# A change to a kernel

A Trainium2 kernel in raw Bass. Each change is traced through the code before it is run; then its result is given, and at the end why.

## The inputs

From the reference program:

~~~python
kernel_name = 'mk_decoder_preln_d1_seqx_r4_a8ff14'
~~~

The reference program's inputs, by name, type and shape:

~~~text
x: float32 [8, 512, 256]
ctx_1024: float32 [8, 512, 256]
L0_attn_Wqkv: float32 [256, 768]
L0_attn_bqkv: float32 [768]
L0_attn_Wln: float32 [256, 256]
L0_attn_bln: float32 [256]
L0_xattn_Wq: float32 [1024, 256]
L0_xattn_bq: float32 [1024]
L0_xattn_Wk: float32 [1024, 256]
L0_xattn_bk: float32 [1024]
L0_xattn_Wv: float32 [1024, 256]
L0_xattn_bv: float32 [1024]
L0_xattn_Wo: float32 [256, 1024]
L0_xattn_bo: float32 [256]
L0_ffn_router_w: float32 [256, 16]
L0_ffn_router_b: float32 [16]
L0_ffn_w1: float32 [16, 256, 512]
L0_ffn_b1: float32 [16, 512]
L0_ffn_w2: float32 [16, 512, 256]
L0_ffn_b2: float32 [16, 256]
~~~

## The kernel

This version passes the check below. Parts that the changes do not touch are left out, as marked.

~~~python
from contextlib import ExitStack
import numpy as np
import concourse.bass as bass
from concourse import mybir
F32 = mybir.dt.float32
F32R = mybir.dt.float32r
BF16 = mybir.dt.bfloat16
I32 = mybir.dt.int32
ACT = mybir.ActivationFunctionType
ALU = mybir.AluOpType
AX = mybir.AxisListType
P = 128
B, S, D = 8, 512, 256
N_TILES = S // P
KC = D // P
H, HD = 16, 64
INNER = H * HD
PAIRS = H // 2
E, TOPK, FF = 16, 4, 512
FC = FF // P
TOKENS = B * S
ALL_TILES = TOKENS // P
ROWS = 256
# ... lines 24 to 30 stand in the diff
PAY = D + 1 + E
PAD_STEP = PAY - D
# ... lines 33 to 38 stand in the diff
    def __init__(self, nc, stack, name, events, step=1):
# ... lines 40 to 46 stand in the diff
        return self.sem
class Waits:
    def __init__(self, engine):
        self.engine, self.passed = engine, {}
    def wait_ge(self, signal, event, when=True):
        if when and self.passed.get(id(signal), 0) < signal.value[event]:
            self.engine.wait_ge(signal.sem, signal.value[event])
            self.passed[id(signal)] = signal.value[event]
class Phase:
    def __init__(self, nc, stack, sems, name):
        self.nc, self.stack, self.sems, self.name = nc, stack, sems, name
    def sb(self, name, shape, dtype=F32):
        return self.stack.enter_context(self.nc.sbuf_tensor(f"{self.name}_{name}", shape, dtype))
    def bank(self, name):
        return self.stack.enter_context(self.nc.psum_tensor(f"{self.name}_{name}", [P, 512], F32))
    def banks(self, name, n):
        return self.stack.enter_context(self.nc.psum_tensor(f"{self.name}_{name}", [P, n, 512], F32))
    def counts(self, name, events):
        return Signal(self.nc, self.sems, f"{self.name}_{name}", events)
    def landed(self, name, events):
        return Signal(self.nc, self.sems, f"{self.name}_{name}", events, 16)
class Ahead:
    def __init__(self, nc, stack, cT0, xT0):
        sb = lambda name, shape, dtype=F32: stack.enter_context(nc.sbuf_tensor(f"ahead_{name}", shape, dtype))
# ... lines 71 to 82 left out
        self.landed_before = sb("landed_before", [1, -(-MOE_TILES // NY) * NY])
class Kept:
    def __init__(self, nc, stack, ahead):
        sb = lambda name, shape, dtype=F32: stack.enter_context(nc.sbuf_tensor(f"kept_{name}", shape, dtype))
# ... lines 87 to 91 left out
class Tables:
    def __init__(self, sb, scr):
        self.scr, self.scr_i, self.of_tile = scr, sb("scr_i", [P, E], I32), sb("of_tile", [P, 7])
    @staticmethod
    def of_part(part):
        return ["one", "up", "tiles_i", "tiles", *(("less",) if part else ()), "cum", "hit", "owner", "hit_tiles", "before",
                *(("some", "first", "behind", "here", "used", "owner_some") if part else ()), "row",
                *(("row_used",) if part else ()), ("meets", 1), ("meets", 2), *(("row_on",) if part else ()), "row_up", "row_at",
                *(("row_past", "row_some") if part else ("limit", "part_first", "part")),
                "owner_out", "row_out", ("landed", 1), ("landed", 2)]
    def count_tiles(self, dve, w, done, part, kept, count):
        one, tiles, cum = (self.scr[:, i, :] for i in range(3))
        mult, add, sub = ALU.mult, ALU.add, ALU.subtract
        dve.memset(one, 1.0).then_inc(done.of("one"), 1)
        dve.tensor_scalar(self.scr_i[:], count[:], float(part * (ROWS - 1)), None, add).then_inc(done.of("up"), 1)
        w.wait_ge(done, "up")
        dve.tensor_scalar(self.scr_i[:], self.scr_i[:], ROWS.bit_length() - 1, None, ALU.arith_shift_right
                          ).then_inc(done.of("tiles_i"), 1)
        w.wait_ge(done, "tiles_i")
        dve.tensor_copy(tiles, self.scr_i[:]).then_inc(done.of("tiles"), 1)
        w.wait_ge(done, "tiles")
        if part == 1:
            dve.tensor_tensor(tiles, tiles, kept.used[:], op=sub).then_inc(done.of("less"), 1)
            w.wait_ge(done, "less")
        dve.tensor_tensor_scan(cum, one, tiles, 0.0, mult, add).then_inc(done.of("cum"), 1)
    def find_owners(self, dve, w, done, part, number, kept):
        one, tiles, cum, hit = (self.scr[:, i, :] for i in range(4))
        owner, before, row, some, meets_1, meets_2, used = (self.of_tile[:, i:i + 1] for i in range(7))
# ... lines 120 to 124 left out
        dve.tensor_tensor(tiles, hit, tiles, op=mult).then_inc(done.of("hit_tiles"), 1)
        w.wait_ge(done, "hit_tiles")
        dve.tensor_reduce(before, tiles, AX.X, add).then_inc(done.of("before"), 1)
        if part == 1:
            behind, here = (self.scr[:, i, :] for i in (4, 5))
            dve.tensor_scalar(some, owner, float(E), None, ALU.is_lt).then_inc(done.of("some"), 1)
            dve.tensor_tensor(behind[:, 0:1], one[:, 0:1], hit[:, 0:1], op=sub).then_inc(done.of("first"), 1)
            dve.tensor_tensor(behind[:, 1:E], hit[:, 0:E - 1], hit[:, 1:E], op=sub).then_inc(done.of("behind"), 1)
            w.wait_ge(done, "behind")
            dve.tensor_tensor(here, behind, kept.used[:], op=mult).then_inc(done.of("here"), 1)
# ... lines 135 to 137 left out
    def find_rows(self, dve, w, done, part, number, kept, count):
        cum = self.scr[:, 2, :]
        owner, before, row, some, meets_1, meets_2, used = (self.of_tile[:, i:i + 1] for i in range(7))
        mult, add, sub = ALU.mult, ALU.add, ALU.subtract
        w.wait_ge(done, "owner_some" if part else "before")
        dve.tensor_tensor(row, number[:], before, op=sub).then_inc(done.of("row"), 1)
# ... lines 144 to 147 left out
        for back, meets in ((1, meets_1), (2, meets_2)):
            dve.tensor_scalar(meets, row, float(back - 1), float(ADD_STEP), ALU.is_le, mult).then_inc(done.of(("meets", back)), 1)
# ... lines 150 to 153 left out
        dve.tensor_scalar(row, row, float(ROWS), None, mult).then_inc(done.of("row_up"), 1)
# ... lines 155 to 157 left out
        if part == 1:
# ... lines 159 to 161 left out
        else:
            dve.tensor_scalar(cum, cum, float(SURE_TILES), None, ALU.min).then_inc(done.of("limit"), 1)
            w.wait_ge(done, "limit")
            dve.tensor_copy(kept.used[:, 0:1], cum[:, 0:1]).then_inc(done.of("part_first"), 1)
            dve.tensor_tensor(kept.used[:, 1:E], cum[:, 1:E], cum[:, 0:E - 1], op=sub).then_inc(done.of("part"), 1)
    def transpose(self, pe, w, done, bank, ident):
        w.wait_ge(done, done.order[-5])
        for i, column in enumerate((0, 2, 4, 5)):
            m = pe.transpose(bank[0:1, i * P:(i + 1) * P], self.of_tile[:, column:column + 1], ident[:])
        return m
    def give_out(self, dve, done, part, bank, ahead, routing):
        first, n = (0, SURE_TILES) if part == 0 else (SURE_TILES, LATE_TILES)
        dve.tensor_copy(routing["owner"][:, first:first + n], bank[0:1, 0:n]).then_inc(done.of("owner_out"), 1)
        dve.tensor_copy(routing["first_row"][:, first:first + n], bank[0:1, P:P + n]).then_inc(done.of("row_out"), 1)
        for back in (1, 2):
            skip = back if part == 0 else 0
            dve.tensor_tensor(routing["landed"][back - 1][:, first + skip:first + n], bank[0:1, (1 + back) * P + skip:(1 + back) * P + n],
                              ahead.landed_before[:, first + skip - back:first + n - back], op=ALU.add
                              ).then_inc(done.of(("landed", back)), 1)
def split3(a, b):
    (ah, al), (bh, bl) = a, b
    return ((al, bh), (ah, bl), (ah, bh))
def f32(ap):
    return ap.bitcast(F32)
def row_of(vector, n):
    return vector.rearrange("(a n) -> a n", a=1).broadcast_to([P, n])
def over_tiles(row, tiles):
    return row.rearrange("p (a c) -> p a c", a=1).broadcast_to([P, tiles, row.shape[1]])
def over_columns(ap, n):
    return ap.rearrange("p (t a) -> p t a", a=1).broadcast_to([P, ap.shape[1], n])
def first_attention(nc, sems, d, x1_dram, W, ahead, routing):
    with ExitStack() as stack:
        p = Phase(nc, stack, sems, "a1")
        sb, signal, landed = p.sb, p.counts, p.landed
# ... lines 196 to 227 left out
        batches, inputs = list(range(B)), list(range(B + 1))
        halves = [(b, u) for b in batches for u in range(2)]
        tiles = [(b, t) for b in batches for t in range(N_TILES)]
# ... lines 231 to 259 left out
        x1_stored = [landed(f"x1_stored{i}", batches[i::2]) for i in range(2)]
# ... lines 261 to 270 left out
        def sync(sp):
# ... lines 272 to 290 left out
            for b in range(B + 1):
# ... lines 292 to 300 left out
                if b == 4:
                    w.wait_ge(x1_stored[0], 0)
                    sp.dma_start(ahead.x1_0[:], x1_dram[0]).then_inc(x1_back.of(0), 16)
# ... lines 304 to 307 left out
                if b >= 1:
                    sp.dma_start(x1_dram[b - 1], x1[(b - 1) % 2][:]).then_inc(x1_stored[(b - 1) % 2].of(b - 1), 16)
        def tensor(pe):
# ... lines 311 to 358 left out
            for b in range(B + 1):
# ... lines 360 to 362 left out
                if done >= 0:
# ... lines 364 to 385 left out
                    w.wait_ge(vl_bias, "sum")
# ... lines 387 to 420 left out
        def scalar(act):
# ... lines 422 to 475 left out
            for b in range(B + 1):
# ... lines 477 to 495 left out
                if k is not None:
# ... lines 497 to 499 left out
                    act.activation(W[name][0][:, c, :], chunk_in, ACT.Copy).then_inc(chunk_hi.of(k), 1)
# ... lines 501 to 518 left out
        def vector(dve):
# ... lines 520 to 550 left out
            def take_vv(b, t):
                w.wait_ge(vl_bias, "sum")
# ... lines 553 to 577 left out
            def weigh_q(b):
# ... lines 579 to 583 left out
                dve.tensor_scalar(r[:], r[:], EPS_NORM, float(S) ** 0.5, ALU.max, mult).then_inc(s4_b.of(b), 1)
# ... lines 585 to 589 left out
            def take_y(b, u):
                w.wait_ge(xb_ev, (b, u))
                w.wait_ge(qf_ev, b)
                w.wait_ge(x1_stored[b % 2], b - 2, b >= 2)
# ... lines 594 to 616 left out
            dve.tensor_reduce(w_mean[:], stage[:, :, 0:512].rearrange("p k (j n) -> p k j n", j=2), AX.X, add
                              ).then_inc(w_mean_of.of("sum"), 1)
            w.wait_ge(w_mean_of, "sum")
# ... lines 620 to 639 left out
            dve.tensor_reduce(b_mean[:], bias[:, 0:512].rearrange("p (j n) -> p j n", j=2), AX.X, add
                              ).then_inc(b_mean_of.of("sum"), 1)
            w.wait_ge(b_mean_of, "sum")
# ... lines 643 to 648 left out
            for b in range(B + 1):
                done = b - 1
                if b < B:
                    for t in range(2):
                        take_qk(b, t)
                    if b == 0:
# ... lines 655 to 660 left out
                        dve.tensor_tensor(bias[:, 768:1024], NB[:, 0:D], bln[:], op=add).then_inc(vl_bias.of("sum"), 1)
# ... lines 662 to 717 left out
        def gpsimd(pool):
# ... lines 719 to 753 left out
            for e_ in range(E):
                pool.memset(ahead.ebase[:, e_:e_ + 1], float(e_ * REGION + 1))
            pool.iota(ahead.number[:], [[0, 1]], base=0, channel_multiplier=1, allow_small_or_imprecise_dtypes=True)
            pool.iota(ahead.region[:], [[REGION, E]], base=0, channel_multiplier=0, allow_small_or_imprecise_dtypes=True)
            for i_ in range(4):
# ... lines 759 to 765 stand in the diff
                if b < B:
                    add_x(b, 0)
                if 1 <= b < B:
# ... lines 769 to 798 left out
PROB_AT = {3: 0, 2: 512, 1: 896, 0: 1152}
# ... lines 800 to 808 left out
OF_LOAD = {e_: i for i, (first, last) in enumerate(LOAD_W2) for e_ in range(first, last)}
W2_ORDER, LOW_W2 = (3, 4, 5, 6, 7, 14, 15, 0, 1, 2, 8, 9, 10, 11, 12, 13), 13
ROUTE = ("logits", "top", "shift")
CHOOSE = ("sum", "inv", "prob", "top8")
MARK = ("guard", "marked", "mask", "mask16")
# ... lines 814 to 820 stand in the diff
    high_w2, low_w2 = ((lambda *mine, step=step: [(step, e_) for e_ in W2_ORDER[slice(*mine)]]) for step in ("high_w2", "low_w2"))
    for n in range(B * PAIRS + 1):
        b, p = divmod(n, PAIRS)
        done, coming = b - 1, b + 1
        turns = [("turn", (n - 1, i)) for i in range(len(TURNS))] if n >= 1 else []
        finish = [("weigh", n - 1), ("keep", n - 1)] if n >= 1 else []
        sent = done if p == 7 else done - 1
# ... lines 828 to 831 left out
        gap, first, middle, second = [], [], [], []
# ... lines 833 to 858 left out
        plan += gap + [("even", (n, 3)), *turns[4:], ("even", (n, 2))]
        plan += [("project_k", n + 1)] if n + 1 < B * PAIRS else []
        plan += first
        plan += [("project_q", n + 1)] if n + 1 < B * PAIRS else []
        plan += [("scores", (n, 1)), ("soften", (n, 1)), *middle, ("even", (n, 1)), *second, *finish, *scatters]
    b, end = B - 1, B * PAIRS - 1
    plan += [*(("scatter", (b - 1, i, end, 1)) for i, _ in SCATTER_AT[1]), ("add_b2", (b - 1, 1)),
# ... lines 866 to 872 stand in the diff
        p = Phase(nc, stack, sems, "xa")
        sb, signal, landed = p.sb, p.counts, p.landed
        plan = attention_plan()
        upper = lambda name, shape: projecting.enter_context(nc.sbuf_tensor(f"xa_{name}", shape, F32R, side="right"))
        oT = tuple(sb(f"oT_{part}", [P, PAIRS // 2, S], F32R) for part in ("hi", "lo"))
        Wo = tuple(sb(f"Wo_{part}", [P, PAIRS, D], F32R) for part in ("hi", "lo"))
# ... lines 879 to 883 left out
        region, landed_before, b2s = ahead.region, ahead.landed_before, ahead.b2s
# ... lines 885 to 902 left out
        tables = Tables(sb, lg)
# ... lines 904 to 917 left out
        batches = list(range(B))
# ... lines 919 to 945 left out
        b2_pe, b2_ev = (signal(n, [(b, u) for b in batches for u in range(2)]) for n in ("b2_pe", "b2_ev"))
        x2_out = landed("x2_out", batches)
        id_set = signal("id_set", batches)
        w2_in, w2_hi = [landed(f"w2_in{i}", [i]) for i in range(len(LOAD_W2))], signal("w2_hi", W2_ORDER)
        x3_pe, x3_ev = signal("x3_pe", blocks), signal("x3_ev", blocks)
        lg_pe, pos_pe, tables_pe = signal("lg_pe", batches), signal("pos_pe", batches), signal("tables_pe", [0])
        r_dve = signal("r_dve", [(at, n) for step, at in plan for n in ROUTING.get(step, ())])
# ... lines 953 to 962 stand in the diff
        for step, at in plan:
            by = {"turn_gates": (gates_ev, at), "add_b2": (b2_ev, at), "transpose_x": (x_lo, at), "project_k": (k_lo, at), "project_q": (q_lo, at),
                  "project_v": (v_ev, at), "turn": (t_ev, at), "weigh": (o_lo, at), "output": (x2_ev, at),
                  "transpose_x3": (x3_ev, at), "route": (r_dve, (at, "logits")), "place": (r_dve, (at, "count")),
                  "tables_turn": (t_dve, ("landed", 2))}.get(step)
# ... lines 968 to 971 left out
        def bank(step, at):
            return work[bank_of[step, at] % len(work)]
        def sync(sp):
            w = Waits(sp)
            for step, at in plan:
                if step == "load":
                    b = at
                    w.wait_ge(x2_ev, (b - 2, 1, 1), b >= 2)
                    w.wait_ge(x1_stored[b % 2], b)
                    sp.dma_start(x1[b % 2][:], x1_dram[b]).then_inc(x1_in[b % 2].of(b), 16)
                    w.wait_ge(c_lo, b - 1, b >= 2)
                    sp.dma_start(ctx32[:], d['ctxT'][b].rearrange("(k p) s -> p k s", p=P)).then_inc(ctx_in.of(b), 16)
                elif step == "add_b2" and at[1] == 1:
                    b = at[0]
                    w.wait_ge(b2_ev, at)
                    sp.dma_start(out[b * S:(b + 1) * S, :].rearrange("(t p) c -> p t c", p=P), x2[:]
                                 ).then_inc(x2_out.of(b), 16)
                elif step == "load_w2":
                    end, (first, last) = B * PAIRS - 1, LOAD_W2[at]
                    w.wait_ge(k_pe, end - PAIRS)
                    w.wait_ge(v_pe, v_tiles[-1])
                    w.wait_ge(k_pe, end, at >= 2)
                    w.wait_ge(s_pe, (end - 1, 1, 1), at >= 3)
                    w.wait_ge(q_pe, end, at >= 4)
                    w.wait_ge(s_pe, (end, (3, 2, 1)[at - 4], 1) if at >= 4 else None, at >= 4)
                    sp.dma_start(f32(W2_lo[:, first * WE:last * WE]).rearrange("p (k n) -> p k n", n=D),
                                 d['w2'][first:last].rearrange("e (k p) n -> p (e k) n", p=P)).then_inc(w2_in[at].of(at), 16)
                elif step == "first_loads":
                    w.wait_ge(pos_pe, B - 2)
                    sp.dma_start(kept.b1T, d['b1T']).then_inc(b1_in.of(0), 16)
# ... lines 1002 to 1008 stand in the diff
                                     ).then_inc(first_in[j].of(j), 16)
                        own = sp.value_load(routing["owner"][0:1, j:j + 1], min_val=0, max_val=E - 1)
# ... lines 1011 to 1013 left out
            for i, load in enumerate(first_in):
                w.wait_ge(load, i % 2)
        def tensor(pe):
# ... lines 1017 to 1022 left out
            for step, at in plan:
# ... lines 1024 to 1164 left out
                elif step == "tables_turn":
                    PJ = work_bank(step, at)
                    tables.transpose(pe, w, t_dve, PJ, ident).then_inc(tables_pe.of(0), 1)
        def scalar(act):
            w = Waits(act)
            act.dma_start(Wo32, d['WoT'].rearrange("(k p) n -> p k n", p=P)).then_inc(Wo_in.of(0), 16)
            for step, at in plan:
# ... lines 1172 to 1220 left out
                elif step == "keep":
                    b, pr = divmod(at, PAIRS)
                    w.wait_ge(pv_pe, (at, 1))
                    before = (b, 0, 1) if pr >= PAIRS // 2 else (b - 1, 1, 1)
                    w.wait_ge(out_pe, before if before in out_pe.value else None, before in out_pe.value)
                    w.wait_ge(x1_stored[0], B - 2)
                    w.wait_ge(x1_stored[1], B - 1)
# ... lines 1228 to 1242 left out
                elif step == "high_w2":
# ... lines 1244 to 1246 left out
                    w.wait_ge(pv_pe, (B * PAIRS - 1, 1), W2_ORDER.index(at) >= 4)
# ... lines 1248 to 1256 left out
        def vector(dve):
            w = Waits(dve)
            def stats_of(n, b, x):
                stats, mv, rstd = norms[n]
                w.wait_ge(ln[n]["norm"], b - 1, b - 1 in ln[n]["norm"].value)
# ... lines 1262 to 1277 left out
            for step, at in plan:
# ... lines 1279 to 1318 left out
                elif step == "even":
# ... lines 1320 to 1324 left out
                    for odd in range(2):
                        for i in ROWS_OF[blk]:
                            part = prob[n % 2][:, odd, PROB_AT[i]:PROB_AT[i] + (i + 1) * P]
                            m = dve.tensor_scalar(part, part, sums[n % 2][:, i, odd:odd + 1], None, ALU.mult)
                    m.then_inc(s_norm.of(at), 1)
                elif step == "output":
# ... lines 1331 to 1333 left out
                    w.wait_ge(x2_out, b - 1, g == 1 and b >= 1)
# ... lines 1335 to 1346 left out
                    dve.tensor_tensor(Wo[1][:], Wo32, f32(Wo[0][:]), op=ALU.subtract).then_inc(Wo_lo.of(0), 1)
                elif step == "find3":
                    w.wait_ge(x2_ev, (at, 1, 1))
# ... lines 1350 to 1356 stand in the diff
                    w.wait_ge(lg_pe, b)
                    dve.tensor_tensor(lg[:], bank(step, at)[:, 0:N_TILES * E].rearrange("p (t e) -> p t e", t=N_TILES),
                                      over_tiles(rb[:], N_TILES), op=ALU.add).then_inc(r_dve.of((b, "logits")), 1)
# ... lines 1360 to 1364 left out
                elif step == "choose":
                    b, pr = at, probs[:, :, 0:E]
                    w.wait_ge(r_act, b)
                    dve.tensor_reduce(red[:], pr, AX.X, ALU.add).then_inc(r_dve.of((b, "sum")), 1)
                    w.wait_ge(r_dve, (b, "sum"))
# ... lines 1370 to 1376 left out
                elif step == "mark":
                    b = at
                    w.wait_ge(r_dve, (b, "top8"))
                    dve.tensor_copy(top8[:, :, TOPK:8], sentinel[:]).then_inc(r_dve.of((b, "guard")), 1)
# ... lines 1381 to 1389 left out
                elif step == "weigh_gates":
# ... lines 1391 to 1394 left out
                    dve.tensor_tensor(pr, pr, mask[:], op=ALU.mult).then_inc(r_dve.of((b, "kept")), 1)
                    w.wait_ge(r_dve, (b, "kept"))
# ... lines 1397 to 1420 left out
                elif step == "place":
# ... lines 1422 to 1433 left out
                    dve.tensor_tensor(key[:], key[:], mask[:], op=ALU.mult).then_inc(r_dve.of((b, "key_masked")), 1)
                    w.wait_ge(r_dve, (b, "key_masked"))
                    for t in range(N_TILES):
# ... lines 1437 to 1443 stand in the diff
                    tables.count_tiles(dve, w, t_dve, 0, kept, count)
                    tables.find_owners(dve, w, t_dve, 0, number, kept)
                    tables.find_rows(dve, w, t_dve, 0, number, kept, count)
                elif step == "tables_turn":
                    w.wait_ge(tables_pe, 0)
                    tables.give_out(dve, t_dve, 0, bank(step, at), ahead, routing)
        def gpsimd(pool):
            w = Waits(pool)
            pool.memset(f32(gates[:]), 0.0).then_inc(gates_zero.of(0), 1)
            for step, at in plan:
                if step in ("find2", "find3"):
                    n, b = int(step[-1]), at
# ... lines 1456 to 1458 left out
                elif step == "norm2":
                    b = at
                    w.wait_ge(ln[2]["norm"], b)
                    pool.tensor_tensor(x1[b % 2][:], x1[b % 2][:], over_tiles(bo, N_TILES), op=ALU.add
# ... lines 1463 to 1469 stand in the diff
                    w.wait_ge(ln[3]["norm"], b)
                    w.wait_ge(r_dve, (b, "weight"))
                    w.wait_ge(id_set, b)
                elif step == "scatter":
                    b, part, n, blk = at
                    w.wait_ge(s_norm, (n, blk))
                    for i in range(part * ALL_ROWS // SCATTERS, (part + 1) * ALL_ROWS // SCATTERS):
# ... lines 1477 to 1483 stand in the diff
            block.scalar(scalar)
# ... lines 1485 to 1493 stand in the diff
        W2_hi, W2_lo = held["w2_hi"], held["w2_lo"]
        ident, rows_i, xn3, pads = ahead.ident, kept.rows_i[(B - 1) % 2], kept.xn3, ahead.spare
        b1T, left = kept.b1T, ahead.bits[:].rearrange("p a b -> p (a b)").bitcast(F32)[:, E * FC:]
        scr, tails = left[:, 0:6 * E].rearrange("p (i e) -> p i e", e=E), left[:, 6 * E:6 * E + NT * RT * (PAY - D)]
        tail = [tails[:, i * RT * (PAY - D):(i + 1) * RT * (PAY - D)].rearrange("p (a c) -> p a c", a=RT) for i in range(NT)]
        x_in = [*kept.x_in, sb("x2", [P, RT, PAY]), xn3[:, 0:RT, :], xn3[:, RT:2 * RT, :]]
        tables, pad_i = Tables(sb, scr), sb("pad_i", [1, E], I32)
# ... lines 1501 to 1510 left out
        XB = [p.bank(f"X{i}") for i in range(2)]
        HB = [p.bank(f"H{i}") for i in range(4)]
        YB = [p.bank(f"Y{i}") for i in range(2)]
        owner_i, row_i = routing["owner"], routing["first_row"]
        flat = lambda t: t.rearrange("p a b -> p (a b)")
        tiles = list(range(MOE_TILES))
        halves = [(j, u) for j in tiles for u in range(FC // 2)]
        pad_set, pad_at = signal("pad_set", ["zero", "id"]), signal("pad_at", [0])
# ... lines 1519 to 1528 stand in the diff
        h_pe, gelu, h_hi, h_lo = (signal(n, halves) for n in ("h_pe", "gelu", "h_hi", "h_lo"))
        y_pe, y_ev = signal("y_pe", tiles), signal("y_ev", tiles)
        plan = [("load_x", 2), ("load_w1", 2), ("split_w1", 0), ("transpose", 0), ("split_w1", 1), ("load_w1", 3), ("load_x", 3)]
        late = {5: ("count_tiles", None), 7: ("find_owners", None), 9: ("find_rows", None)}
        for j in range(MOE_TILES + 1):
            step_of = {"load_w1": j + 4, "load_x": j + 4, "transpose": j + 1, "hidden": j, "split_w1": j + 2, "results": j - 1}
# ... lines 1535 to 1541 stand in the diff
        def sync(sp):
# ... lines 1543 to 1550 stand in the diff
                    w.wait_ge(tail_set, j - NX, j >= NX)
                    row = sp.value_load(row_i[0:1, j:j + 1], min_val=0, max_val=E * REGION - ROWS)
                    sp.dma_start(x_in[j % NX][:], rows_dram[bass.ds(row, ROWS), :].rearrange("(p a) c -> p a c", p=P)
# ... lines 1554 to 1561 left out
                elif step == "load_w1":
                    w.wait_ge(t_dve, ("landed", 2), j >= SURE_TILES)
# ... lines 1564 to 1568 left out
        def tensor(pe):
            w = Waits(pe)
            for step, j in plan:
                if step == "turn_tables":
                    w.wait_ge(x_hi, TURN_AT)
                    w.wait_ge(x_lo, TURN_AT)
                    tables.transpose(pe, w, t_dve, XB[0], ident).then_inc(tables_pe.of(0), 1)
                elif step == "transpose":
# ... lines 1577 to 1579 left out
                    w.wait_ge(t_dve, ("landed", 2), j == TURN_AT + 2)
# ... lines 1581 to 1599 left out
                elif step == "results":
                    bank = YB[j % 2]
                    w.wait_ge(y_ev, j - 2, j >= 2)
                    w.wait_ge(low_w2, W2_ORDER[-1])
                    w.wait_ge(t_dve, ("landed", 2), j >= SURE_TILES)
# ... lines 1605 to 1614 left out
        def scalar(act):
            w = Waits(act)
            for step, j in plan:
# ... lines 1618 to 1635 left out
                elif step == "results":
                    w.wait_ge(y_pe, j)
                    w.wait_ge(x2_out, B - 1)
                    w.wait_ge(added[j % NY], (j - NY, RT - 1), j >= NY)
                    w.wait_ge(tail_set, j)
                    w.wait_ge(t_dve, ("landed", 2), j >= SURE_TILES)
# ... lines 1642 to 1646 left out
        def vector(dve):
            w = Waits(dve)
            for step, j in plan:
                if step == "low_w2":
                    mine = slice(j * WE, (j + 1) * WE)
                    dve.tensor_tensor(W2_lo[:, mine], f32(W2_lo[:, mine]), f32(W2_hi[:, mine]), op=ALU.subtract
                                      ).then_inc(low_w2.of(j), 1)
                elif step == "count_tiles":
                    dve.tensor_tensor(pad_i[:], routing["count"][0:1, :], ahead.region[:], op=ALU.add).then_inc(pad_at.of(0), 1)
                    tables.count_tiles(dve, w, t_dve, 1, kept, routing["count"])
                elif step == "find_owners":
                    tables.find_owners(dve, w, t_dve, 1, ahead.number, kept)
                elif step == "find_rows":
                    tables.find_rows(dve, w, t_dve, 1, ahead.number, kept, routing["count"])
                elif step == "give_tables":
                    w.wait_ge(tables_pe, 0)
                    tables.give_out(dve, t_dve, 1, XB[0], ahead, routing)
                elif step == "split_w1":
                    w.wait_ge(w1_loaded[j % NW], j, j >= FIRST)
                    w.wait_ge(h_pe, (j - 2, FC // 2 - 1), j >= 2)
                    dve.tensor_copy(flat(w1[j % 2][0][:]), flat(w1_raw[j % NW])).then_inc(w1_hi.of(j), 1)
                    w.wait_ge(w1_hi, j)
                    dve.tensor_tensor(flat(w1[j % 2][1][:]), flat(w1_raw[j % NW]), f32(flat(w1[j % 2][0][:])),
                                      op=ALU.subtract).then_inc(w1_lo.of(j), 1)
                    w.wait_ge(gelu, (j - 2, FC // 2 - 1), j >= 2)
                    w.wait_ge(t_dve, ("landed", 2), j >= SURE_TILES)
                    own = dve.value_load(owner_i[0:1, j:j + 1], min_val=0, max_val=E - 1)
                    dve.tensor_copy(b1[j % 2][:], b1T[:, bass.ds(own * FC, FC)]).then_inc(b1_ev.of(j), 1)
                elif step == "transpose":
                    w.wait_ge(x_loaded[j % NX], j, j >= FIRST)
                    w.wait_ge(added[(j - NT) % NY], (j - NT, RT - 1), j >= NT)
# ... lines 1678 to 1681 left out
                elif step == "hidden":
                    for u in range(FC // 2):
                        fs = slice(2 * u, 2 * u + 2)
                        w.wait_ge(h_hi, (j, u))
                        dve.tensor_tensor(hT[j % 2][1][:, fs, :], h32[:, fs, :], f32(hT[j % 2][0][:, fs, :]),
# ... lines 1687 to 1696 stand in the diff
                i = pool.iota(pads[:, ID + a * PAD_STEP:ID + a * PAD_STEP + 1].bitcast(I32), [[1, 1]], base=TOKENS + a,
                              channel_multiplier=RT)
            i.then_inc(pad_set.of("id"), 1)
            for step, j in plan:
                if step == "results":
# ... lines 1702 to 1715 stand in the diff
                    for a in range(RT):
                        pool.indirect_dma_start(out, bass.IndirectOffsetOnAxis(tail[j % NT][:, a, 0:1].bitcast(I32), 0),
                                                y[j % NY][:, a, :], None, compute_op=ALU.add
                                                ).then_inc(added[j % NY].of((j, a)), 16)
            for j in tiles[-NY:]:
                w.wait_ge(added[j % NY], (j, RT - 1))
# ... lines 1722 to 1727 left out
def routing_tiles(nc, stack):
    sb = lambda n, shape, dt=F32: stack.enter_context(nc.sbuf_tensor("routing_" + n, shape, dt))
    return {"count": sb("count", [P, E]), "owner": sb("owner", [1, MOE_TILES], I32),
            "landed": [sb(f"landed{i}", [1, MOE_TILES], I32) for i in range(2)],
            "first_row": sb("first_row", [1, MOE_TILES], I32)}
def decoder_layer(nc, d, out):
    with ExitStack() as stack:
        scratch = lambda n, shape: nc.dram_tensor(n, shape, F32, kind="Internal").ap()
        x1_dram = scratch("x1_rows", [B, P, N_TILES, D])
        rows_dram = scratch("expert_rows", [E * REGION, PAY])
        projecting = ExitStack()
        W = {name: tuple(projecting.enter_context(nc.sbuf_tensor(f"{name}_{part}", [P, KC, INNER], F32R, side="right"))
# ... lines 1740 to 1742 left out
        routing = routing_tiles(nc, stack)
        ahead = Ahead(nc, stack, cT0, xT0)
        early = ExitStack()
        first = early.enter_context(nc.semaphore("first"))
        x1_stored = first_attention(nc, early, d, x1_dram, W, ahead, routing)
        spent = range(first.num, early.enter_context(nc.semaphore("spent")).num + 1)
        held = {}
        def hold(name):
# ... lines 1751 to 1759 stand in the diff
    take = lambda name: np.asarray(inputs[name])
    own = {n: take(f"L0_attn_{n}") for n in ("Wqkv", "bqkv", "Wln", "bln")}
    own |= {n: take(f"L0_xattn_{n}") for n in ("bq", "bk", "bv", "bo")}
# ... lines 1763 to 1777 left out
~~~

## The check

Each version is built for the chip and then run in the instruction-level simulator with its race detector on. The run must end, and the outputs must be finite and agree with the reference within bounds. A version can fail by a data race, a semaphore race, a deadlock, NaN or inf, wrong values, a read of memory that it has not written, or a refusal by the build. The simulator fills memory that was never written with NaN and refuses most reads of bytes that still belong to an earlier tile.

## Change 1, to the kernel above

~~~diff
--- before.py
+++ after.py
@@ -24,7 +24,9 @@
 RT = ROWS // P
 REGION = TOKENS + ROWS
 MOE_TILES = (TOKENS * TOPK + E * (ROWS - 1)) // ROWS
-SURE_TILES = -(-((B - 1) * S * TOPK - E * (ROWS - 1)) // ROWS)
+FULL_AT_LEAST = -(-((B - 1) * S * TOPK - E * (ROWS - 1)) // ROWS)
+SURE_TILES = 20
+assert SURE_TILES <= FULL_AT_LEAST
 LATE_TILES = MOE_TILES - SURE_TILES
 WE = KC * FF
 ID, GATE = D, D + 1
@@ -33,6 +35,7 @@
 GATE_AT = (0, 32, 64)
 NY = 3
 ADD_STEP = 16 * RT
+ADDS_FROM = 16 * N_TILES * TOPK * ((B - 1) // NY)
 LN_EPS, EPS_SUM, EPS_NORM = 1e-5, 1e-7, 1e-12
 NEG = -1e30
 class Signal:
@@ -40,7 +43,11 @@
         self.sem = stack.enter_context(nc.semaphore(name))
         self.order = list(events)
         self.value = {event: (i + 1) * step for i, event in enumerate(self.order)}
-        self.given = 0
+        self.given, self.step = 0, step
+    def go_on(self, events):
+        self.value |= {event: (len(self.order) + i + 1) * self.step for i, event in enumerate(events)}
+        self.order += events
+        return self
     def of(self, event):
         assert self.order[self.given] == event, (self.sem, self.order[self.given], event)
         self.given += 1
@@ -759,7 +766,7 @@
                 pool.memset(ahead.probs[:, :, E + i_:E + i_ + 1], float(-1 - i_))
                 pool.memset(ahead.sentinel[:, :, i_:i_ + 1], float(-1 - i_))
             pool.memset(routing["count"][:], 0.0)
-            pool.iota(ahead.landed_before[:].rearrange("a (n y) -> a n y", y=NY), [[ADD_STEP, -(-MOE_TILES // NY)], [0, NY]], base=0,
+            pool.iota(ahead.landed_before[:].rearrange("a (n y) -> a n y", y=NY), [[ADD_STEP, -(-MOE_TILES // NY)], [0, NY]], base=ADDS_FROM,
                       channel_multiplier=0, allow_small_or_imprecise_dtypes=True)
             for b in range(B + 1):
                 done = b - 1
@@ -814,7 +821,7 @@
 WEIGH = ("kept", "kept_sum", "kept_inv", "weight", "gate_hi", "gate_again", "gate_lo")
 PLACE = ("pos", "count", "key", "key_masked", "key8")
 ROUTING = {"route": ROUTE, "choose": CHOOSE, "mark": MARK, "weigh_gates": WEIGH, "place": PLACE}
-SCATTERS, ALL_ROWS, SCATTERS_FIRST = 8, N_TILES * TOPK, 2
+SCATTERS, ALL_ROWS = 8, N_TILES * TOPK
 SCATTER_AT = {7: ((0, 3), (1, 2), (2, 1)), 0: ((3, 3), (4, 2), (5, 1)), 1: ((6, 3), (7, 2))}
 def attention_plan():
     plan = [("project_k", 0), ("project_v", (0, 0)), ("project_q", 0), ("project_v", (0, 1))]
@@ -866,7 +873,7 @@
              *high_w2(4, 12), *low_w2(3, 6), ("output", (b, 1, 0)), *low_w2(6, 8), ("output", (b, 1, 1)), ("find3", b), ("norm3", b),
              ("tables_turn", None), ("first_loads", None), ("transpose_x3", (b, 0)), ("transpose_x3", (b, 1)),
              *high_w2(12, E), *low_w2(8, LOW_W2), ("route", b), ("choose", b), ("mark", b), ("weigh_gates", b), ("place", b), ("turn_gates", b),
-             *(("scatter", (b, i, end, 1)) for i in range(SCATTERS_FIRST)), ("add_b2", (b, 0)), ("add_b2", (b, 1))]
+             ("add_b2", (b, 0)), ("add_b2", (b, 1))]
     return plan
 def cross_attention(nc, sems, spent, d, x1_dram, x1_stored, out, rows_dram, routing, W, projecting, ahead, kept, hold):
     with ExitStack() as stack:
@@ -953,10 +960,10 @@
         t_dve = signal("t_dve", Tables.of_part(0))
         b1_in = landed("b1_in", [0])
         first_in = landed("first_x0", [0]), landed("first_x1", [1]), landed("first_w0", [0]), landed("first_w1", [1])
+        of_batch = lambda b: b % NY if b < (B - 1) // NY * NY else NY
         r_act, r_rows = signal("r_act", batches), signal("r_rows", batches)
-        scattered = landed("scattered", [(b, t, k) for b in batches[:-1] for t in range(N_TILES) for k in range(TOPK)])
-        scattered_last = [landed(f"scattered_last{u}", [(B - 1, t, k) for t in range(u * RT, (u + 1) * RT) for k in range(TOPK)])
-                          for u in range(N_TILES // RT)]
+        scattered = [landed(f"scattered{i}", [(b, t, k) for b in batches[:-1] if of_batch(b) == i for t in range(N_TILES) for k in range(TOPK)])
+                     for i in range(NY + 1)]
         last_scatter = (N_TILES - 1, TOPK - 1)
         bank_of, turn = {}, 0
         freed_by = []
@@ -1002,7 +1009,7 @@
                     w.wait_ge(t_dve, ("landed", 2))
                     w.wait_ge(c_lo, B - 1)
                     w.wait_ge(x2_ev, (B - 2, 1, 1))
-                    w.wait_ge(scattered, (B - 2, *last_scatter))
+                    w.wait_ge(scattered[of_batch(B - 2)], (B - 2, *last_scatter))
                     for j, tile in enumerate((ahead.ctx32[:], ahead.x1_0[:].rearrange("p t c -> p (t c)").rearrange("p (k n) -> p k n", k=KC))):
                         row = sp.value_load(routing["first_row"][0:1, j:j + 1], min_val=0, max_val=E * REGION - ROWS)
                         sp.dma_start(kept.x_in[j][:], rows_dram[bass.ds(row, ROWS), :].rearrange("(p a) c -> p a c", p=P)
@@ -1350,7 +1357,7 @@
                     stats_of(3, at, x2)
                 elif step == "norm3":
                     b = at
-                    w.wait_ge(scattered, (b - 1, *last_scatter), b >= 1)
+                    w.wait_ge(scattered[of_batch(b - 1)], (b - 1, *last_scatter), b >= 1)
                     apply_norm(3, b, x2, xn3)
                 elif step == "route":
                     b = at
@@ -1437,7 +1444,7 @@
                         i = dve.max(key8[:, t, :], key[:, t, :])
                     i.then_inc(r_dve.of((b, "key8")), 1)
                     w.wait_ge(r_dve, (b, "key8"))
-                    w.wait_ge(scattered, (b - 2, *last_scatter), b >= 2)
+                    w.wait_ge(scattered[of_batch(b - 2)], (b - 2, *last_scatter), b >= 2)
                     dve.tensor_scalar(rows_i[b % 2][:], key8[:, :, 0:TOPK], -1.0, None, ALU.add).then_inc(r_rows.of(b), 1)
                 elif step == "tables":
                     w.wait_ge(r_dve, (B - 2, "count"))
@@ -1463,7 +1470,7 @@
                                        ).then_inc(x1_bias.of(b), 1)
                 elif step == "place":
                     b = at
-                    w.wait_ge(scattered, (b - 1, *last_scatter), b >= 1)
+                    w.wait_ge(scattered[of_batch(b - 1)], (b - 1, *last_scatter), b >= 1)
                     pool.iota(xn3[:, :, ID:ID + 1].bitcast(I32), [[P, N_TILES]], base=b * S, channel_multiplier=1
                               ).then_inc(id_set.of(b), 1)
                     w.wait_ge(r_rows, b)
@@ -1477,7 +1484,7 @@
                         t, k = divmod(i, TOPK)
                         pool.indirect_dma_start(
                             rows_dram, bass.IndirectOffsetOnAxis(rows_i[b % 2][:, t, k:k + 1], 0), xn3[:, t, :], None
-                        ).then_inc((scattered if b < B - 1 else scattered_last[t // RT]).of((b, t, k)), 16)
+                        ).then_inc(scattered[of_batch(b)].of((b, t, k)), 16)
             pool.sem_clear(spent)
         with nc.Block() as block:
             block.tensor(tensor)
@@ -1485,9 +1492,9 @@
             block.vector(vector)
             block.gpsimd(gpsimd)
             block.sync(sync)
-        return scattered_last, x2_out
+        return x2_out, scattered
 NX, NW, NT, FIRST, TURN_AT = 5, 3, 5, 2, 12
-def experts(nc, sems, d, rows_dram, out, routing, held, ahead, kept, scattered, x2_out):
+def experts(nc, sems, d, rows_dram, out, routing, held, ahead, kept, x2_out, sent):
     with ExitStack() as stack:
         p = Phase(nc, stack, sems, "ex")
         sb, signal, landed = p.sb, p.counts, p.landed
@@ -1519,10 +1526,11 @@
         padded = landed("padded", [(e_, a) for e_ in range(E) for a in range(RT)])
         low_w2 = signal("low_w2", W2_ORDER[LOW_W2:])
         t_dve, tables_pe = signal("t_dve", Tables.of_part(1)), signal("tables_pe", [0])
-        last_scatter = (B - 1, N_TILES - 1, TOPK - 1)
+        scattered = [landed(f"scattered{u}", [(t, k) for t in range(u * RT, (u + 1) * RT) for k in range(TOPK)])
+                     for u in range(N_TILES // RT)]
         x_loaded = [landed(f"x_loaded{i}", [j for j in tiles[i::NX] if j >= FIRST]) for i in range(NX)]
-        added = [landed(f"added{i}", [(j, a) for j in tiles[i::NY] for a in range(RT)]) for i in range(NY)]
-        clear = signal("clear", tiles[NY + 2:])
+        added = [sent[i].go_on([(j, a) for j in tiles[i::NY] for a in range(RT)]) for i in range(NY)]
+        clear = signal("clear", tiles[1:])
         t_pe, x_hi, x_lo, tail_set = (signal(n, tiles) for n in ("t_pe", "x_hi", "x_lo", "tail_set"))
         w1_hi, w1_lo, b1_ev = (signal(n, tiles) for n in ("w1_hi", "w1_lo", "b1_ev"))
         w1_loaded = [landed(f"w1_loaded{i}", [j for j in tiles[i::NW] if j >= FIRST]) for i in range(NW)]
@@ -1535,7 +1543,7 @@
             for step, at in step_of.items():
                 plan += [(step, at)] if 0 <= at < MOE_TILES else []
                 plan += [("turn_tables", None)] if step == "transpose" and j == TURN_AT else []
-                plan += [("low_w2", e_) for e_ in W2_ORDER[LOW_W2:]] if step == "hidden" and j == 0 else []
+                plan += [("low_w2", e_) for e_ in W2_ORDER[LOW_W2:]] if step == "transpose" and j == 0 else []
             plan += [("give_tables", None)] if j == TURN_AT else []
             plan += [late[j]] if j in late else []
             plan += [("pad", e_) for e_ in (2 * (j - 6), 2 * (j - 6) + 1) if 0 <= e_ < E]
@@ -1543,8 +1551,8 @@
             w = Waits(sp)
             for step, j in plan:
                 if step == "load_x":
-                    w.wait_ge(scattered[0], (B - 1, RT - 1, TOPK - 1), j == 3)
-                    w.wait_ge(scattered[1], last_scatter, j == 4)
+                    w.wait_ge(scattered[0], (RT - 1, TOPK - 1), j == 3)
+                    w.wait_ge(scattered[1], (N_TILES - 1, TOPK - 1), j == 4)
                     w.wait_ge(t_dve, ("landed", 2), j >= SURE_TILES)
                     w.wait_ge(padded, (E - 1, RT - 1), j >= SURE_TILES)
                     w.wait_ge(t_pe, j - NX, j >= NX)
@@ -1687,10 +1695,9 @@
                                           op=ALU.subtract).then_inc(h_lo.of((j, u)), 1)
         def gpsimd(pool):
             w = Waits(pool)
-            for i in range(SCATTERS_FIRST * ALL_ROWS // SCATTERS, ALL_ROWS):
-                t, k = divmod(i, TOPK)
+            for t, k in (divmod(i, TOPK) for i in range(ALL_ROWS)):
                 pool.indirect_dma_start(rows_dram, bass.IndirectOffsetOnAxis(rows_i[:, t, k:k + 1], 0), xn3[:, t, :], None
-                                        ).then_inc(scattered[t // RT].of((B - 1, t, k)), 16)
+                                        ).then_inc(scattered[t // RT].of((t, k)), 16)
             pool.memset(pads[:], 0.0).then_inc(pad_set.of("zero"), 1)
             w.wait_ge(pad_set, "zero")
             for a in range(RT):
@@ -1702,14 +1709,11 @@
                     w.wait_ge(tail_set, j)
                     w.wait_ge(t_dve, ("landed", 2), j >= SURE_TILES)
                     earlier = [j - back for back in (1, 2) if j >= back]
-                    if j <= NY + 1:
-                        for before in earlier:
-                            w.wait_ge(added[before % NY], (before, RT - 1))
-                    else:
-                        values = [pool.value_load(routing["landed"][j - before - 1][0:1, j:j + 1], min_val=ADD_STEP,
-                                                  max_val=added[before % NY].value[before, RT - 1]) for before in earlier]
-                        for before, value in zip(earlier, values):
-                            pool.wait_ge(added[before % NY].sem, value)
+                    values = [pool.value_load(routing["landed"][j - before - 1][0:1, j:j + 1], min_val=ADD_STEP,
+                                              max_val=added[before % NY].value[before, RT - 1]) for before in earlier]
+                    for before, value in zip(earlier, values):
+                        pool.wait_ge(added[before % NY].sem, value)
+                    if earlier:
                         pool.sem_inc(clear.of(j), 1)
                         w.wait_ge(clear, j)
                     w.wait_ge(y_ev, j)
@@ -1751,9 +1755,9 @@
             held[name] = stack.enter_context(nc.sbuf_tensor("experts_" + name, [P, E * WE], F32R, side="right"))
             return held[name]
         kept = Kept(nc, stack, ahead)
-        scattered, x2_out = cross_attention(nc, stack, spent, d, x1_dram, x1_stored, out, rows_dram, routing, W, projecting, ahead, kept, hold)
+        x2_out, sent = cross_attention(nc, stack, spent, d, x1_dram, x1_stored, out, rows_dram, routing, W, projecting, ahead, kept, hold)
         early.close()
-        experts(nc, stack, d, rows_dram, out, routing, held, ahead, kept, scattered, x2_out)
+        experts(nc, stack, d, rows_dram, out, routing, held, ahead, kept, x2_out, sent)
 def kernel(**inputs):
     import concourse.bacc as bacc
     from concourse.bass_utils import run_bass_kernel_spmd
~~~

### Trace

1. Hunks in order:
 - `SURE_TILES` becomes 20, with an assert against the old expression. `LATE_TILES` follows.
 - `ADDS_FROM` is new.
 - `Signal` gains `step` and `go_on`.
 - `landed_before` starts at `ADDS_FROM`.
 - `SCATTERS_FIRST` and the two early scatter steps of batch 7 go.
 - `scattered` becomes four semaphores chosen by `of_batch`; five waits and one increment are reindexed.
 - The return values and parameters change.
 - Experts create two own `scattered` semaphores; `added` continues `sent[0..2]`; `clear` covers `tiles[1:]`.
 - `low_w2` moves from after hidden 0 to the transpose step at j == 0.
 - Pool issues all 16 scatters of batch 7, and the static branch of its add waits is removed.

2. Constants. (B-1)*S*TOPK = 14336 and E*255 = 4080, so the difference is 10256 and `FULL_AT_LEAST` = 41. 20 <= 41 holds. `MOE_TILES` = 20464 // 256 = 79 and `LATE_TILES` = 59, below the 128 columns each transposed block gives. `ADDS_FROM` = 16*4*4*(7//3) = 512; its names B, N_TILES, TOPK and NY are all defined above it.

3. Does a smaller first part break the tables? Part 0 counts floor(count/256) tiles over seven batches, at least 41 in all, and "limit" clips the running sum at 20, so `kept.used` sums to 20. Part 1 takes ceil(count/256) minus used, never negative, at most 79 - 20 = 59 in total. `give_out` part 1 writes columns 20..78 and reads `landed_before` from 18 up to 77; the tile has 81 columns. The range fits. The middle lines of `find_rows` for part 1 are left out, but they are unchanged and no printed line shows 41 in them.

4. Are part 1's results ready for tile 20? `load_x` 20 stands in iteration 16. The tables are made in iterations 5, 7 and 9, turned and given out at 12; pads run from iteration 6 to 13. Sync waits `("landed", 2)` and `padded` for j >= 20, and both producers sit earlier in the plan than iteration 16. Sync's pads of iteration 13 need no tile past 19. No cycle forms. Engines that read owner or row columns before the hand-out read columns below 20, which DVE does not write at that moment.

5. Counts of the four semaphores. `of_batch`: b < 6 gives b % 3, otherwise 3. Semaphore 0 has batches 0 and 3, semaphore 1 has 1 and 4, semaphore 2 has 2 and 5, semaphore 3 has 6. Each of the first three ends at 2*16*16 = 512, equal to `ADDS_FROM`. Semaphore 3 ends at 256. Batch 7 would map to 3 but no cross step scatters it now: the final plan has only `(b - 1, i, end, 1)` with b = 7. `of` therefore meets its order.

6. The single semaphore implied that all earlier batches had landed; does `first_loads` lose batches 0 to 5? It now waits only on batch 6. Pool's `place` of b waits `scattered[of_batch(b - 1)]` to its last event before any scatter of b is issued. Batch 6's DMAs are thus issued after 5 had landed, 5 after 4, and so on. The chain orders them all. It also keeps two batches on one semaphore from being in flight together: batch 3 is issued after 0 landed. The DMA page of the Trainium skill warns that DMAs in flight together can fill each other's count; here each wait takes a batch's full total.

7. DVE waits: `norm3` of b waits batch b-1 before xn3 is rewritten; `place` of b waits batch b-2 before `rows_i[b % 2]`. Trip b = 3: semaphore 1 at 256 for batch 1. Trip b = 7: semaphore 2 at 512 for batch 5, and norm3 has semaphore 3 at 256. These are right.

8. The removed scatter steps carried `s_norm (end, 1)` before `sem_clear(spent)`. Is the clear still ordered behind every wait on early semaphores? The batch 6 scatters at the end wait the same `s_norm (end, 1)`, and `place` 7 waits `r_rows` 7. Sync's `x1_stored` waits precede the loads feeding batch 7, and scalar's stand at its first `keep`, whose later waits are skipped by `passed`. Both come before the routing of batch 7. The clear remains last on the chain.

9. Batch 7 scatters in the experts block read `rows_i` of slot 1 and `xn3`. Pool's `place` still waits rows, norm, weight and id, and the block has ended. The new semaphores give (RT-1, TOPK-1) = 128 for t 0..1 and likewise 128 for t 2..3; sync waits them at j == 3 and j == 4, before x_in slots 3 and 4 overwrite xn3. `divmod(i, TOPK)` gives the order t, k of the events. Tile 2's load may overlap these scatters, but sure tiles hold only rows of the first seven batches, so the rows differ.

10. `go_on`: values for `added[0]` start at (32 + 1)*16 = 528 for (0, 0) and 544 for (0, 1); tile 3 ends at 576; tile 78 at 512 + 27*32 = 1376. The three-element and two-element keys do not collide. `given` stands at 32, so `of((0, 0))` matches. `order` is a list, and a list is appended.

11. Dynamic waits at j = 1: `landed[0]` column 1, written by part 0 with skip 1, value `landed_before[0]` 512 plus 0 or 32. If the owner changes, 544 = tile 0 landed; if not, 512, already met, and the two tiles hold different tokens of one expert. Bounds 32 to 544 hold. At j = 2: column 2 of both; back 2 has skip 2, so column 2 is written. At j = 4: before 3 gives 544 or 576, before 2 gives 512 or 544. At j = 78: before 77 gives 512 + 32*25 = 1312 or 1344, matching its event value 1344.

12. Is an add on the same token three tiles back ordered? Scalar waits `added[j % NY]` for j - 3 before writing y, and Pool waits `y_ev` j. So tile 3's adds go out after tile 0's landed, and no wait can be filled by a later tile's increment. The initial `out` rows are ordered by scalar's `x2_out` wait. `clear` now counts 1..78; each j >= 1 has a nonempty `earlier`, each increments once, and j = 0 loads nothing.

13. `low_w2` earlier: DVE reads W2_lo and W2_hi, both filled in the previous block, for experts 11, 12, 13 in `W2_ORDER[13:]` order. It waits on nothing, so nothing can lock, and PE still waits the last one before results.

14. Semaphores: cross holds one more than before (4 against 3), experts two where it made three, so the total of named ones is unchanged; the peak while the early ones live rises by one. The room cannot be formed from the printed lines. Uses of `scattered` or `last_scatter` in left-out lines cannot be checked either.

15. Weighing: no fault is found. The riskiest new access is the pair of concurrent adds of tiles 0 to 4, with thresholds built on 512; it is closed by `base=ADDS_FROM` matching the two batches per semaphore and by scalar's j - NY wait. The forecast is a pass, the remainder lying in unseen lines and the semaphore peak.

Verdict before the run: it passes the check (chance of passing: 85 in 100).

### Result

The version passed the check. It also gave the right result on a Trainium2 chip.

## Why change 1 passed

A near version failed with a semaphore race:

~~~text
SemaphoreRace: Pool (I-30450) waits for semaphore $169 ex_added1 >= 1, which can be met by Pool (I-30425) (incremented it to 16) and also by Pool (I-30428) (incremented it to 32): on hardware the wait may pass after either.
~~~

From that version to this one (the hunks that bear on the fault; 9 others are left out):

~~~diff
--- before.py
+++ after.py
@@ -36,4 +36,5 @@
 NY = 3
 ADD_STEP = 16 * RT
+ADDS_FROM = 16 * N_TILES * TOPK * ((B - 1) // NY)
 LN_EPS, EPS_SUM, EPS_NORM = 1e-5, 1e-7, 1e-12
 NEG = -1e30
@@ -43,5 +44,9 @@
         self.order = list(events)
         self.value = {event: (i + 1) * step for i, event in enumerate(self.order)}
-        self.given = 0
+        self.given, self.step = 0, step
+    def go_on(self, events):
+        self.value |= {event: (len(self.order) + i + 1) * self.step for i, event in enumerate(events)}
+        self.order += events
+        return self
     def of(self, event):
         assert self.order[self.given] == event, (self.sem, self.order[self.given], event)
@@ -180,9 +185,5 @@
             dve.tensor_tensor(routing["landed"][back - 1][:, first + skip:first + n], bank[0:1, (1 + back) * P + skip:(1 + back) * P + n],
                               ahead.landed_before[:, first + skip - back:first + n - back], op=ALU.add
-                              ).then_inc(done.of(("sum", back)), 1)
-        for back in (1, 2):
-            first_use = routing["landed"][back - 1][:, first + back:first + back + NY] if part == 0 else routing["landed"][back - 1][:, first:first + 1]
-            w.wait_ge(done, ("sum", back))
-            dve.tensor_scalar(first_use, first_use, 1, None, ALU.max).then_inc(done.of(("landed", back)), 1)
+                              ).then_inc(done.of(("landed", back)), 1)
 def split3(a, b):
     (ah, al), (bh, bl) = a, b
@@ -766,5 +767,5 @@
                 pool.memset(ahead.sentinel[:, :, i_:i_ + 1], float(-1 - i_))
             pool.memset(routing["count"][:], 0.0)
-            pool.iota(ahead.landed_before[:].rearrange("a (n y) -> a n y", y=NY), [[ADD_STEP, -(-MOE_TILES // NY)], [0, NY]], base=0,
+            pool.iota(ahead.landed_before[:].rearrange("a (n y) -> a n y", y=NY), [[ADD_STEP, -(-MOE_TILES // NY)], [0, NY]], base=ADDS_FROM,
                       channel_multiplier=0, allow_small_or_imprecise_dtypes=True)
             for b in range(B + 1):
@@ -960,6 +961,8 @@
         b1_in = landed("b1_in", [0])
         first_in = landed("first_x0", [0]), landed("first_x1", [1]), landed("first_w0", [0]), landed("first_w1", [1])
+        of_batch = lambda b: b % NY if b < (B - 1) // NY * NY else NY
         r_act, r_rows = signal("r_act", batches), signal("r_rows", batches)
-        scattered = landed("scattered", [(b, t, k) for b in batches[:-1] for t in range(N_TILES) for k in range(TOPK)])
+        scattered = [landed(f"scattered{i}", [(b, t, k) for b in batches[:-1] if of_batch(b) == i for t in range(N_TILES) for k in range(TOPK)])
+                     for i in range(NY + 1)]
         last_scatter = (N_TILES - 1, TOPK - 1)
         bank_of, turn = {}, 0
@@ -1468,5 +1471,5 @@
                 elif step == "place":
                     b = at
-                    w.wait_ge(scattered, (b - 1, *last_scatter), b >= 1)
+                    w.wait_ge(scattered[of_batch(b - 1)], (b - 1, *last_scatter), b >= 1)
                     pool.iota(xn3[:, :, ID:ID + 1].bitcast(I32), [[P, N_TILES]], base=b * S, channel_multiplier=1
                               ).then_inc(id_set.of(b), 1)
@@ -1482,5 +1485,5 @@
                         pool.indirect_dma_start(
                             rows_dram, bass.IndirectOffsetOnAxis(rows_i[b % 2][:, t, k:k + 1], 0), xn3[:, t, :], None
-                        ).then_inc(scattered.of((b, t, k)), 16)
+                        ).then_inc(scattered[of_batch(b)].of((b, t, k)), 16)
             pool.sem_clear(spent)
         with nc.Block() as block:
@@ -1527,5 +1530,5 @@
                      for u in range(N_TILES // RT)]
         x_loaded = [landed(f"x_loaded{i}", [j for j in tiles[i::NX] if j >= FIRST]) for i in range(NX)]
-        added = [landed(f"added{i}", [(j, a) for j in tiles[i::NY] for a in range(RT)]) for i in range(NY)]
+        added = [sent[i].go_on([(j, a) for j in tiles[i::NY] for a in range(RT)]) for i in range(NY)]
         clear = signal("clear", tiles[1:])
         t_pe, x_hi, x_lo, tail_set = (signal(n, tiles) for n in ("t_pe", "x_hi", "x_lo", "tail_set"))
@@ -1707,5 +1710,5 @@
                     w.wait_ge(t_dve, ("landed", 2), j >= SURE_TILES)
                     earlier = [j - back for back in (1, 2) if j >= back]
-                    values = [pool.value_load(routing["landed"][j - before - 1][0:1, j:j + 1], min_val=1,
+                    values = [pool.value_load(routing["landed"][j - before - 1][0:1, j:j + 1], min_val=ADD_STEP,
                                               max_val=added[before % NY].value[before, RT - 1]) for before in earlier]
                     for before, value in zip(earlier, values):
~~~

The easiest break is a Pool add wait for a tile that does not depend on its predecessor. The near version had a fresh `ex_added1` and clamped such a threshold with `dve.tensor_scalar(first_use, first_use, 1, None, ALU.max)`. The message shows the result: `>= 1` can be met at 16 or at 32. These are likely the two adds of tile 1, seen from tile 2's wait. Neither increment had been waited for.

Here `added = [sent[i].go_on(...)]` continues a semaphore that already stands at 512, and `base=ADDS_FROM` makes 512 the threshold for "no dependence". Batches 3, 4 and 5 bring the three semaphores to 512. Pool waits for each full total in `place` of batches 4, 5 and 6, through `w.wait_ge(scattered[of_batch(b - 1)], ...)`. The wait is therefore met before any add is issued.

A true dependence on tile 1 gives 544, which needs both of its adds. For later tiles the lower threshold is the total up to three tiles earlier, which Scalar's `added[j % NY]` wait and Pool's `y_ev` wait already order. The deciding rule comes from the message: a wait must not be open to an increment that it does not count, unless that increment is ordered after the wait or after the increments that it counts. The DMA page's warning about partial counts agrees with it.

The trace in hindsight. The forecast was right. Steps 5, 6, 11 and 12 together decide it: 512 per semaphore, Pool's chain of full waits, thresholds of 512 or 544, and Scalar's wait three tiles back. Step 11 says "512, already met" without naming Pool's own waits; step 6 supplies them.

Step 1 is false in "five waits": the cross-attention part reindexes four, in `first_loads`, `norm3`, and `place` on DVE and on Pool, plus one increment. Nothing rests on that count.

The pass settles the doubt of step 14 about semaphore room and left-out uses of `scattered` or `last_scatter`, as far as the build goes. Step 3 rested partly on left-out lines of `find_rows`.

To carry over. When waits take thresholds computed at run time, check the value used for "no dependence": it must be already met by increments that the engine has waited for, or be a total such that each increment beyond it is ordered after the wait or after the increments that make up the total, not a small number that the first of several DMAs in flight can meet. If a semaphore is carried into a later phase, recount its final value against the base added to every threshold.
